# A change to a kernel

A Trainium2 kernel in raw Bass. Each change is traced through the code before it is run; then its result is given, and at the end why.

## The inputs

From the reference program:

~~~python
kernel_name = 'mk_recurrent_d1_jaxref_r4_6f8e87'
~~~

The reference program's inputs, by name, type and shape:

~~~text
L0_attn_x: float32 [4, 512, 512]
L0_attn_w_qkv: float32 [512, 1536]
L0_attn_w_out: float32 [512, 512]
L0_attn_q_gamma: float32 [32]
L0_attn_k_gamma: float32 [32]
L0_ffn_wq_gate: int32 [1408, 512]
L0_ffn_s_gate: float32 [1408]
L0_ffn_wq_up: int32 [1408, 512]
L0_ffn_s_up: float32 [1408]
L0_ffn_wq_down: int32 [512, 1408]
L0_ffn_s_down: float32 [512]
~~~

## The kernel

This version passes the check below. Parts that the changes do not touch are left out, as marked.

~~~python
from contextlib import ExitStack
import numpy as np
import concourse.bass as bass
from concourse import mybir
ALU = mybir.AluOpType
ACT = mybir.ActivationFunctionType
AX = mybir.AxisListType
F32 = mybir.dt.float32
F32R = mybir.dt.float32r
BF16 = mybir.dt.bfloat16
I32 = mybir.dt.int32
B, N, H = 4, 512, 512
# ... lines 13 to 21 left out
MT = HID // P
# ... lines 23 to 27 left out
ST_OPS = [[(0, 0, 512)], [(1, 0, 384), (3, 384, 128)], [(2, 0, 256)]]
# ... lines 29 to 32 left out
NOP = len(ST_OPS)
ST_W = [sum(o[2] for o in ops) for ops in ST_OPS]
ST_AT = [sum(ST_W[:e]) for e in range(NOP)]
UO = HG * NOP
RING = 4
# ... lines 38 to 40 left out
HALVES = 2 * MT
# ... lines 42 to 45 left out
def wait(eng, sem, value):
    if isinstance(value, int) and value <= 0:
        return
    eng.wait_ge(sem, value)
# ... lines 50 to 54 left out
def build(nc, x, w_qkv, w_out, q_gamma, k_gamma, w_gu, s_gate, s_up, w_down, s_down,
          cos_tab, sin_tab, ident, mask_w, s_dram, rd_dram, wg_dram, hf_dram, out):
    top = ExitStack()
    with top:
# ... lines 59 to 118 left out
        wgu = sb("wgu", [P, RING, KT, P], F32R)
# ... lines 120 to 170 left out
        xn_ok, xt_full, xt_hi, xt_lo = sem("xn_ok"), sem("xt_full"), sem("xt_hi"), sem("xt_lo")
        qkv_full, sq_ok, vh_ok, ss_ok, rr_ok = (sem(n) for n in ("qkv_full", "sq_ok", "vh_ok", "ss_ok", "rr_ok"))
        qn_ok, vl_ok, rope_ok, qp_ok = (sem(n) for n in ("qn_ok", "vl_ok", "rope_ok", "qp_ok"))
        th_ok, tl_ok, tq_full, tk_full = (sem(n) for n in ("th_ok", "tl_ok", "tq_full", "tk_full"))
        tq_ev, tk_ev = sem("tq_ev"), sem("tk_ev")
# ... lines 176 to 182 left out
        wi_in, wg_out, wg_in = ([sem(f"{n}{s}") for s in range(k)] for n, k in (("wi_in", 3), ("wg_out", RING), ("wg_in", RING)))
        wgc_ok, sc_in, sc_ok, gu_full = (sem(n) for n in ("wgc_ok", "sc_in", "sc_ok", "gu_full"))
# ... lines 185 to 205 left out
        DOWN_MID = {57: ((0, 0, 2), (0, 2, 4)), 58: ((0, 4, 6), (0, 6, 8))}
        DOWN_AT = {59: ((0, 8, MT), (1, 0, 3)), 60: ((1, 3, 8),),
                   61: ((1, 8, MT), (2, 0, 4)), 62: ((2, 4, 8),), 63: ((2, 8, MT),)}
        LATE_SPLIT = {}
        for b in range(2, B):
            LATE_SPLIT.update({4 * (b - 1) + t: tuple(2 * NC * b + v for v in part)
                               for t, part in ((1, (0, 1, 2)), (2, (3, 4)), (3, (5,)))})
        def halves(c):
            for b in range(B):
                rel = c - 16 * b - FIRST[b]
                if 0 <= rel < len(PER_BEAT[b]):
                    first = HALVES * b + sum(PER_BEAT[b][:rel])
                    return list(range(first, first + PER_BEAT[b][rel]))
            return []
        def half_at(c, index):
            found = halves(c)[index:index + 1]
            return found[0] if found else None
        def there(index, count):
            return not isinstance(index, int) or 0 <= index < count
        SM_A, SM_B, SM_C = [(0,), (0,), (0,), (0,)], [(), (1,), (1,), (2,)], [(), (), (2, 3), (3, 4)]
        SM_T = [(), (), (), (1,)]
        NB = B * G * TB
        def at(c, first):
            d, t = divmod(c - first, 16)
            return (d, t) if t < TB else (0, None)
        def xt_at(c):
            b, k = c // 16 + 1, c % 16
            if b == 1:
                return [(b, 2 * (k - 9)), (b, 2 * (k - 9) + 1)] if k in (9, 10) else []
            return [(b, k - 7)] if 7 <= k <= 10 and b < B else []
        def xt_bank(b, t):
            return GU_PS if b > 1 else (GU_PS if t % 2 else W_PS) if b else FILL_XT[t]
        def columns(b, t, part=0):
            return slice(part * NW, part * NW + NW) if 4 * b + t == B * TB - 1 else slice(0, H)
        def down_bank(t, part=0):
            return LATE_PS[0] if part else DN_PS[t]
        def qkv_bank(n):
            return FILL_QKV[n] if n < len(FILL_QKV) else QKV_PS
        def staged(g, k=0, parts=KT):
            w = 3 * GC if g < G else H
            at = KT * (H + (G - 1 - g) * 3 * GC) if g < G else 0
            return stage[:, at + k * w:at + (k + parts) * w]
        def ln_at(r, c):
# ... lines 249 to 255 stand in the diff
        def on_at(i, g):
            return (on4[:, 0, :], on4[:, 1, :]) if g == 0 and i // G % 2 == 0 else (on_h[:, g, :], on_l[:, g, :])
        def out_at(c):
            d, t = at(c, 23)
            return (d, t) if t is not None and 0 <= d < B - 1 else None
        def late_turn(c):
            return out_at(c) or c <= HALVES // 2 - 3
        def int_at(q):
            return (s_sb[:, 0, :], sdb[:], spare[:, 0:N])[q % 3]
        def load_x(eng, b, t):
            eng.dma_start(xr[:, t, :], x[b, t * P:(t + 1) * P, :]
                          if isinstance(b, int) else
                          x[bass.ds(b, 1), t * P:(t + 1) * P, :].rearrange("o p d -> (o p) d")
                          ).then_inc(x_in[t], 16)
        @block.sync
        def _(sp):
            def load_w(g):
                source = w_qkv[:, g * KT * 3 * GC:(g + 1) * KT * 3 * GC] if g < G else w_out
                sp.dma_start(staged(g), source).then_inc(w_in[g], 16)
            def int_load(q):
                wait(sp, wgc_ok, q - 2)
                sp.dma_start(int_at(q).bitcast(I32), w_gu[q]).then_inc(wi_in[q % 3], 16)
            def scratch_store(q):
                sp.wait_ge(wgc_ok, q + 1)
                sp.dma_start(wg_dram[q], wgu[:, q % RING].rearrange("p k n -> p (k n)").bitcast(F32)
                             ).then_inc(wg_out[q % RING], 16)
            def scratch_load(qq):
                s = qq % RING
                wait(sp, gu_full, qq - RING + 1)
                wait(sp, wg_out[s], 16 * len(range(s, HALVES, RING)))
                sp.dma_start(wgu[:, s].rearrange("p k n -> p (k n)").bitcast(F32), wg_dram[qq % HALVES]
                             ).then_inc(wg_in[s], 16)
            def next_load(qq):
                if qq is not None and HALVES <= qq + RING < HALVES * B:
                    scratch_load(qq + RING)
            def first_batch(qq):
                if qq is not None and qq < HALVES:
                    scratch_store(qq)
                    if qq + 3 < HALVES:
                        int_load(qq + 3)
            def hidden_store(qq):
                if qq is not None and qq % 2:
                    n = qq // 2
# ... lines 299 to 306 left out
            def load_hf(v):
                b, a, (m0, m1) = v // (2 * NC), v // NC % 2, CHUNKS[v % NC]
                raw = hf_raw[2 * (b % 2) + a][:, m0:m1, :]
                src = hf_dram[b, m0:m1, :, a * NW:(a + 1) * NW].rearrange("m p n -> p m n")
                sp.dma_start(raw, src).then_inc(hf_in[v % (2 * NC)], 16)
# ... lines 312 to 349 left out
            def beat(r, c):
# ... lines 351 to 356 left out
                next_load(half_at(c - 1, 1))
# ... lines 358 to 363 left out
                hidden_store(half_at(c - 1, 1))
# ... lines 365 to 374 left out
                first_batch(half_at(c + 1, 0))
                if k == 1 and there((c - 5) // 4, B * G):
                    den_in((c - 5) // 4)
                next_load(half_at(c, 0))
                hidden_store(half_at(c, 0))
                first_batch(half_at(c + 1, 1))
# ... lines 381 to 387 left out
                for m in LOAD_WD.get(c, ()):
                    sp.wait_ge(qkv_full, 52 if m < 6 else 56)
                    load_wd(m)
                for v in LOAD_HF.get(c, ()):
# ... lines 392 to 395 left out
                        sp.wait_ge(st_full, NOP * 60)
                    for a in range(2):
                        sp.wait_ge(hf_out[a], 16 * ((MT * (v // (2 * NC) + 1) + 1 - a) // 2))
                    load_hf(v)
            def fill():
                load_x(sp, 0, 0)
                load_x(sp, 0, 1)
                sp.dma_start(idf[:], ident).then_inc(id_in, 16)
                load_w(0)
                load_x(sp, 0, 2)
                load_x(sp, 0, 3)
                for dst, src in ((ctab, cos_tab), (stab, sin_tab), (gam[:, 0, :], q_gamma.to_broadcast([P, HD])),
                                 (gam[:, 1, :], k_gamma.to_broadcast([P, HD]))):
                    sp.dma_start(dst, src).then_inc(c_in, 16)
                load_w(1)
                for q in range(3):
                    int_load(q)
                sp.dma_start(msk_w[:], mask_w).then_inc(msk_in, 16)
                load_w(2)
                sp.dma_start(sgu[:, 0, :], s_gate).then_inc(sc_in, 16)
                sp.dma_start(sgu[:, 1, :], s_up).then_inc(sc_in, 16)
                load_w(3)
                load_w(G)
                for qq in range(3):
                    first_batch(qq)
                hidden_store(1)
                first_batch(3)
                first_batch(4)
                m0_out(0, 3, 0)
                first_batch(5)
            fill()
            run_beats(sp, beat)
            def load_xs(b, t):
                rows = slice(t * P, (t + 1) * P)
                for a, src in ((0, x), (1, s_dram)):
                    v = src[b, rows, :] if isinstance(b, int) else \
                        src[bass.ds(b, 1), rows, :].rearrange("o p d -> (o p) d")
                    sp.dma_start(xs[:, t, a, :], v).then_inc(xs_in[t], 16)
            def store(b, t, part=0):
                cols = columns(b, t, part)
                sp.wait_ge(res_ok, 4 * b + t + part + 1)
                sp.dma_start(out[b, t * P:(t + 1) * P, cols], res[:, t % 2, cols]).then_inc(r_out[t % 2], 16)
# ... lines 438 to 448 stand in the diff
            for v in range(NC):
                load_hf(4 * NC + v)
            for n in range(B * TB):
                b, t = divmod(n, TB)
                if t == 0 and 0 < b < B - 1:
                    sp.wait_ge(dn_full, 4 * b)
                    for v in range(NC if b == 1 else 0, 2 * NC):
                        load_hf(2 * NC * (b + 1) + v)
                if TB + 2 < n <= 2 * TB + 2:
                    s_store(B - 1, n - TB - 3)
                if n:
                    store(*divmod(n - 1, TB))
                    if n - 1 + TB < B * TB:
                        nb, nt = divmod(n - 1 + TB, TB)
                        if nb == B - 1:
                            wait(sp, s_out[nt % 2], 16 * (2 * (B - 1) + nt // 2 + 2))
                        load_xs(nb, nt)
            store(B - 1, TB - 1)
            store(B - 1, TB - 1, 1)
            for n in range(2):
                sp.wait_ge(r_out[n], 16 * (2 * B + n))
        @block.gpsimd
        def _(pool):
            pool.memset(kst[KS:KS + 1, :, :, :].bitcast(F32), 1.0).then_inc(ones_ok, 1)
            pool.wait_ge(ones_ok, 1)
            pool.memset(half[:], -0.5).then_inc(ones_ok, 1)
            pool.memset(sq[:, :, :, HD:HD + 1], HD * RMS_EPS).then_inc(ones_ok, 1)
            pool.memset(va[:, :, :, :, 2 * HD:VW].bitcast(F32), 1.0).then_inc(ones_ok, 1)
            pool.wait_ge(ones_ok, 4)
            def tables():
                pool.wait_ge(c_in, 16 * 4)
                for a in range(2):
                    def gamma(lo, n):
                        return gam[:, a, lo:lo + n].rearrange("p (o d) -> p o d", o=1).to_broadcast([P, TB, n])
                    pool.tensor_tensor(cg[:, :, a, :], ctab, gamma(0, HD), ALU.mult).then_inc(tab_ok, 1)
                    for lo, hi in ((0, HD // 2), (HD // 2, 0)):
                        pool.tensor_tensor(sg[:, :, a, lo:lo + HD // 2], stab[:, :, lo:lo + HD // 2],
                                           gamma(hi, HD // 2), ALU.mult).then_inc(tab_ok, 1)
                pool.wait_ge(tab_ok, 2 * 3)
            def first_rstd(t):
                s, o = t % 2, t // 2
                pool.wait_ge(ln_v, t + 1)
# ... lines 491 to 524 left out
            def keep_past(j, e):
                pool.wait_ge(pl_ok, NOP * j + e + 1)
                for _, c0, _ in ST_OPS[e]:
                    a = ST_AT[e] + c0
# ... lines 529 to 539 left out
            def beat(r, c):
# ... lines 541 to 552 left out
                if t is not None:
# ... lines 554 to 560 left out
                for g, k in LATE_W.get(c, ()):
# ... lines 562 to 592 left out
        def _(act):
# ... lines 594 to 599 left out
            def xt_high(b, t):
                n = 4 * b + t
                act.wait_ge(xt_full, n + 1)
                if t == 0:
                    wait(act, gu_full, HALVES * b)
                wait(act, qkv_full, 4 * (4 * b - 1) + t + 1)
                act.activation(xnt_h[:, :, t * P:(t + 1) * P], xt_bank(b, t)[:].rearrange("p (k n) -> p k n", k=KT),
                               ACT.Copy).then_inc(xt_hi, 1)
            def square(n, s, v, t):
                act.wait_ge(qkv_full, n + 1)
                wait(act, ss_ok, n - 1)
                act.activation(sq[:, s, :, 0:HD], qkv_bank(n)[:, 0:2 * GC].rearrange("p (h d) -> p h d", d=HD),
                               ACT.Square).then_inc(sq_ok, 1)
                act.activation(va[:, v, t, :, 0:HD],
                               qkv_bank(n)[:, 2 * GC:3 * GC].rearrange("p (h d) -> p h d", d=HD),
                               ACT.Copy).then_inc(vh_ok, 1)
# ... lines 616 to 621 left out
            def q_evac(n, par, t):
# ... lines 623 to 625 left out
                act.activation(qst[0:KS, par, :, t * P:(t + 1) * P],
                               W_PS[0:KS, :].rearrange("p (h n) -> p h n", h=HG), ACT.Copy).then_inc(tq_ev, 1)
            def k_evac(n, par, t):
                act.wait_ge(tk_full, n + 1)
                act.activation(kst[0:KS, par, :, t * P:(t + 1) * P],
                               W_PS[0:KS, :].rearrange("p (h n) -> p h n", h=HG), ACT.Copy).then_inc(tk_ev, 1)
# ... lines 632 to 657 left out
            def gate(qq):
                if qq is None or qq % 2:
                    return
                n = qq // 2
                wait(act, sc_ok, 1)
                act.wait_ge(gu_full, qq + 1)
# ... lines 664 to 666 left out
            def gu_weights(qq):
                if qq is None or qq >= HALVES:
                    return
                s = qq % RING
                act.wait_ge(wi_in[qq % 3], 16 * (qq // 3 + 1))
                wait(act, gu_full, qq - RING + 1)
                wait(act, wg_out[s], 16 * (qq // RING))
                act.activation(wgu[:, s].rearrange("p k n -> p (k n)"), int_at(qq).bitcast(I32),
                               ACT.Copy, bias=-ZERO).then_inc(wgc_ok, 1)
            def high(v):
                b, a, (m0, m1) = v // (2 * NC), v // NC % 2, CHUNKS[v % NC]
                if v == NC:
                    act.wait_ge(gu_full, HALVES * B)
                    act.wait_ge(qkv_full, NB)
                if v == 2 * NC:
                    act.wait_ge(st_full, NOP * NB)
                if v == 3 * NC:
                    act.wait_ge(pv_ok, NOP * NB)
                if b > 1 and v % (2 * NC) == 0:
                    act.wait_ge(dn_full, 4 * (b - 1))
                s = 2 * (b % 2) + a
                act.wait_ge(hf_in[v % (2 * NC)], 16 * (b + 1))
                act.activation(ht_h[s][:, m0:m1, :], hf_raw[s][:, m0:m1, :], ACT.Copy).then_inc(hh_ok, 1)
# ... lines 690 to 694 left out
            def beat(r, c):
# ... lines 696 to 712 left out
                gate(half_at(c - 1, 1))
# ... lines 714 to 728 left out
                gu_weights(half_at(c + 1, 0))
                gate(half_at(c, 0))
                if len(xt_at(c)) == 1:
                    xt_high(*xt_at(c)[0])
                for v in SPLIT_HF.get(c, ()) if c < 59 else ():
                    high(v)
                gu_weights(half_at(c + 1, 1))
# ... lines 736 to 750 left out
                for v in SPLIT_HF.get(c, ()) if c > 58 else ():
                    high(v)
# ... lines 753 to 758 left out
            def first_square(n):
                square(n, n % 2, n // 4, n % 4)
            def fill():
                xt_high(0, 0)
                xt_high(0, 1)
                split_w(0)
                first_square(0)
                xt_high(0, 2)
                first_square(1)
                xt_high(0, 3)
                split_w(1)
                gu_weights(0)
                first_square(2)
                gu_weights(1)
                gu_weights(2)
                t_high(0, 0)
                gate(0)
                first_square(3)
                turned(0)
                t_high(1, 1)
                turned_k(0)
                turned(1)
                first_square(4)
                t_high(2, 0)
                turned_k(1)
                turned(2)
                first_square(5)
                t_high(3, 1)
                turned_k(2)
                gate(2)
                gu_weights(3)
                turned(3)
                t_high(4, 0)
                gu_weights(4)
                turned_k(3)
                split_w(2)
                turned(4)
                first_square(6)
                turned_k(4)
                split_w(3)
                gu_weights(5)
            fill()
            run_beats(act, beat)
# ... lines 802 to 813 stand in the diff
                for v in LATE_SPLIT.get(n, ()):
                    high(v)
                outer(b, t)
                if TB + 1 < n <= 2 * TB + 1:
                    s_evac(B - 1, n - TB - 2, LATE_PS[n - TB - 2])
            outer(B - 1, TB - 1, 1)
        @block.vector
        def _(dve):
            def w_low(g, parts):
                dve.wait_ge(w_hi, g + 1)
                dve.tensor_tensor(wq[:, g, 1, 0:parts, :].rearrange("p k n -> p (k n)"), staged(g, 0, parts),
                                  wq[:, g, 0, 0:parts, :].rearrange("p k n -> p (k n)").bitcast(F32),
                                  ALU.subtract).then_inc(w_lo, 1)
            def ln_stats(b, t):
                n = 4 * b + t
                s, o = t % 2, 0 if b else t // 2
                wait(dve, x_in[t], 16 * (b + 1))
                dve.bn_stats(st6[:, s, 0:6], xr[:, t, :]).then_inc(ln_s, 1)
                dve.wait_ge(ln_s, n + 1)
                dve.tensor_copy(st6[:, s, 6:7], st6[:, s, 0:1])
                dve.bn_aggr(mv[:, s, 2 * o:2 * o + 2], st6[:, s, 0:6]).then_inc(ln_a, 1)
                dve.wait_ge(ln_a, n + 1)
                dve.tensor_scalar(ve[:, s, o:o + 1], mv[:, s, 2 * o + 1:2 * o + 2], LN_EPS, None, ALU.add).then_inc(ln_v, 1)
            def ln_apply(b, t):
                n = 4 * b + t
                s, o = t % 2, 0 if b else t // 2
                dve.wait_ge(ln_r, n + 1)
                dve.tensor_scalar(xr[:, t, :], xr[:, t, :], mv[:, s, 2 * o:2 * o + 1], rstd[:, s, o:o + 1],
                                  ALU.subtract, ALU.mult).then_inc(xn_ok, 1)
            def xt_low(b, t):
                n = 4 * b + t
                dve.wait_ge(xt_hi, n + 1)
                cols = slice(t * P, (t + 1) * P)
                dve.tensor_tensor(xnt_l[:, :, cols], xt_bank(b, t)[:].rearrange("p (k n) -> p k n", k=KT),
                                  xnt_h[:, :, cols].bitcast(F32), ALU.subtract).then_inc(xt_lo, 1)
            def squares(n, s):
                dve.wait_ge(sq_ok, n + 1)
                wait(dve, rr_ok, n - 1)
                dve.tensor_reduce(ss[:, s, :], sq[:, s], AX.X, ALU.add).then_inc(ss_ok, 1)
            def v_low(n, v, t):
                dve.wait_ge(vh_ok, n + 1)
                dve.tensor_tensor(va[:, v, t, :, HD:2 * HD],
                                  qkv_bank(n)[:, 2 * GC:3 * GC].rearrange("p (h d) -> p h d", d=HD),
                                  va[:, v, t, :, 0:HD].bitcast(F32), ALU.subtract).then_inc(vl_ok, 1)
# ... lines 858 to 864 left out
            def rope_sum(n, s):
                dve.wait_ge(rope_ok, n + 1)
                wait(dve, tl_ok, n - 1)
# ... lines 868 to 870 left out
            def t_low(n, s):
                dve.wait_ge(th_ok, n + 1)
                dve.tensor_tensor(tt[:, s, :, 2:5:2, :], qp[:, s, :].rearrange("p (a h d) -> p h a d", a=2, h=HG),
                                  tt[:, s, :, 0:4:3, :].bitcast(F32), ALU.subtract).then_inc(tl_ok, 1)
# ... lines 875 to 910 left out
            def gated(qq):
                if qq is None:
                    return
                n, m = qq // 2, qq // 2 % MT
                dve.wait_ge(gu_full, qq + 1)
                dve.wait_ge(th_gate, n + 1)
                if qq % 2 == 0:
# ... lines 918 to 927 left out
            def scaled(b, t, part=0):
                n, cols = 4 * b + t + part, columns(b, t, part)
                dve.wait_ge(dn_full, n + 1)
                wait(dve, g_ok, n - 1 - part)
                dve.tensor_tensor(yt[:, t % 2, cols], down_bank(t, part)[:, cols], sdb[:, cols], ALU.mult).then_inc(y_ok, 1)
            def low(v):
                s, (m0, m1) = 2 * (v // (2 * NC) % 2) + v // NC % 2, CHUNKS[v % NC]
                dve.wait_ge(hh_ok, v + 1)
                dve.tensor_tensor(ht_l[s][:, m0:m1, :], hf_raw[s][:, m0:m1, :],
                                  ht_h[s][:, m0:m1, :].bitcast(F32), ALU.subtract).then_inc(hl_ok, 1)
            def beat(r, c):
# ... lines 939 to 942 left out
                up = half_at(c - 1, 1) is not None and half_at(c - 1, 1) % 2
                if up:
                    gated(half_at(c - 1, 1))
# ... lines 946 to 949 left out
                if not up:
                    gated(half_at(c - 1, 1))
# ... lines 952 to 975 left out
                gated(half_at(c, 0))
                if len(xt_at(c)) == 1:
                    xt_low(*xt_at(c)[0])
                for v in LOW_HF.get(c, ()) if c < 59 else ():
                    low(v)
# ... lines 981 to 983 left out
                if t is not None:
# ... lines 985 to 989 left out
                if t is not None:
                    ln_apply(b, t)
                for m in LOAD_WD.get(c - 2, ()):
                    wd_weights(m)
                for v in LOW_HF.get(c, ()) if c > 58 else ():
                    low(v)
                if c == 62:
                    dve.wait_ge(sd_in, 16)
                    scaled(0, 0)
# ... lines 999 to 1030 left out
                squares(3, 1)
                first_v(3)
                maxima(0, 0, (0,))
                rope_sum(2, 0)
                squares(4, 0)
                unit_rms(3, 1)
                first_v(4)
                t_low(2, 0)
                gated(1)
                maxima(0, 1, (0,))
                rope_sum(3, 1)
                squares(5, 1)
                unit_rms(4, 0)
                maxima(0, 1, (1,))
                t_low(3, 1)
                maxima(0, 2, (0,))
                rope_sum(4, 0)
                maxima(0, 2, (1,))
                gated(2)
                maxima(0, 2, (2,))
                t_low(4, 0)
                maxima(0, 2, (3,))
                unit_rms(5, 1)
                maxima(0, 3, (0,))
                maxima(0, 3, (1,))
                maxima(0, 3, (2,))
                rope_sum(5, 1)
                maxima(0, 3, (3,))
                maxima(0, 3, (4,))
                first_v(5)
            fill()
            run_beats(dve, beat)
            def finish(b, t, part=0):
                n, cols = 4 * b + t + part, columns(b, t, part)
                s = t % 2
                dve.wait_ge(g_ok, n + 1)
                wait(dve, xs_in[t], 32 * (b + 1))
                wait(dve, r_out[s], 16 * (2 * b + t // 2))
                dve.tensor_tensor(res[:, s, cols], gt[:, s, cols], xs[:, t, 1, cols], ALU.mult).then_inc(sgx_ok, 1)
                dve.wait_ge(sgx_ok, n + 1)
                dve.tensor_tensor(res[:, s, cols], res[:, s, cols], xs[:, t, 0, cols], ALU.add).then_inc(res_ok, 1)
            low(7)
            low(8)
# ... lines 1074 to 1086 stand in the diff
            for n in range(TB + 1, B * TB):
                b, t = divmod(n, TB)
                for v in LATE_SPLIT.get(n, ()):
                    low(v)
                scaled(b, t)
                finish(*divmod(n - 1, TB))
            scaled(B - 1, TB - 1, 1)
            finish(B - 1, TB - 1)
            finish(B - 1, TB - 1, 1)
        @block.tensor
        def _(pe):
            def xn_turn(n_, b, t):
                n = 4 * b + t
                pe.wait_ge(xn_ok, n + 1)
                if b == 0:
                    pass
                elif b > 1:
                    wait(pe, hf_ok, MT * b)
                    wait(pe, xt_lo, n)
                elif t % 2:
                    wait(pe, hf_ok, MT * b)
                    wait(pe, xt_lo, n - 1)
                else:
                    wait(pe, xt_lo, n - 1)
                    wait(pe, tk_ev, n_ + 1)
                for k in range(KT):
                    op = pe.transpose(xt_bank(b, t)[:, k * P:(k + 1) * P], xr[:, t, k * P:(k + 1) * P], idf[:])
                op.then_inc(xt_full, 1)
            def w_split(g):
                pe.wait_ge(w_lo, 1 if g == 0 else 2)
                wait(pe, w_lp, (1, 2, 6, 10)[g])
            def project(r, c, half_):
                n, g, t, s = 16 * r + c, c // 4 % 4, c % 4, c % 2
# ... lines 1120 to 1135 stand in the diff
                for a, (x_, w_, k) in list(enumerate(todo))[half_ * m:half_ * m + m]:
                    if n < 16 and a == 2 * KT:
                        w_split(g)
                    op = pe.matmul(qkv_bank(n)[:, 0:3 * GC], x_[:, k, t * P:(t + 1) * P], wq[:, g, w_, k, :],
                                   start=(a == 0), stop=(a == len(todo) - 1))
                if half_:
# ... lines 1142 to 1149 stand in the diff
                op.then_inc((tq_full, tk_full)[a], 1)
            def scores_t(r, c, e):
                n, par, h = NOP * (16 * r + c) + e, c // 4 % 2, c % 4
                if h < 2 and e == 0:
                    wait(pe, m_in if h else m0_in, 16 * (4 * r + c // 4 + 1))
                wait(pe, p_ok, n - 1)
                bank = ST_PS[(NOP * c + e) % 2]
                for j, c0, w in ST_OPS[e]:
                    op = pe.matmul(bank[:, c0:c0 + w], kst[0:KS + 1, par, h, j * P:(j + 1) * P],
                                   qst[0:KS + 1, par, h, j * P:N], start=True, stop=True)
                op.then_inc(st_full, 1)
            def p_v(r, c, e):
                j_, v, h = 16 * r + c, c // 4 % VR, c % 4
                pe.wait_ge(tri_ok, NOP * j_ + e + 1)
                if e == 0:
# ... lines 1165 to 1171 stand in the diff
                                       start=(j == 0 and part is ph), stop=(j == 2 and part is pl))
                op.then_inc(pv_ok, 1)
            def maxima(r, c, ops):
                n, par, qb, w = 16 * r + c, c // 4 % 2, c % 4, (c % 4 + 1) * P
                for o in ops:
# ... lines 1177 to 1183 stand in the diff
                    if SM_OPS[qb][o] == TURN:
                        wait(pe, sm_ok, sm_count(r, c) + 1)
                        pe.transpose(bank[0:TB, 0:P], mx[:, 0:TB], idf[:]).then_inc(sm_full, 1)
                        continue
                    for a, h in enumerate(SM_OPS[qb][o]):
                        op = pe.matmul(bank[:, a * w:(a + 1) * w], qst[0:KS, par, h, qb * P:(qb + 1) * P],
                                       kst[0:KS, par, h, 0:w], start=True, stop=True)
                    op.then_inc(sm_full, 1)
            def max_turn(r, c):
                wait(pe, sm_ok, sm_count(r, c + 1))
                wait(pe, tk_ev, min(16 * r + c + 2, NB) if isinstance(r, int) else 16 * r + c + 2)
                pe.transpose(W_PS[0:(HG - 1) * TB, 0:P], mx[:, TB:], idf[:]).then_inc(mt_full, 1)
            def out_proj(b, t, part, bank=W_PS):
                if t == 0 and part != 1:
                    wait(pe, onl_ok if part else onh_ok, 4 * b + 4)
                todo = [(a, w_, g) for a, w_ in ((0, wo_h), (0, wo_l), (1, wo_h)) for g in range(G)]
                m = len(todo) // 3
                for a, (o_, w_, g) in list(enumerate(todo))[part * m:part * m + m]:
                    op = pe.matmul(bank[:], on_at(4 * b + g, g)[o_][:, t * P:(t + 1) * P], w_[:, g, :],
# ... lines 1203 to 1220 stand in the diff
                    wait(pe, hf_ok, n)
                todo = [(x_, k) for x_ in (xnt_h, xnt_l) for k in range(KT)]
                for a, (x_, k) in enumerate(todo):
                    op = pe.matmul(GU_PS[:], wgu[:, s, k, :], x_[:, k, :],
                                   start=(a == 0), stop=(a == len(todo) - 1))
                op.then_inc(gu_full, 1)
            def down(b, t, m0=0, m1=MT, part=0):
                n, out_ = 4 * b + t, columns(b, t, part)
                wait(pe, y_ok, n - 3)
                if part:
                    pe.wait_ge(s_ev, 4 * (B - 1) + 1)
                if n == 0 and m0 == 0:
                    pe.wait_ge(sq_ok, NB)
                    pe.wait_ge(vh_ok, NB)
                    pe.wait_ge(vl_ok, NB)
                    pe.wait_ge(qn_ok, NB)
                if n == 1:
                    pe.wait_ge(hf_ok, MT * B)
                if n == 2:
                    pe.wait_ge(sm_ok, SM_UNIT * B * G)
                for m in range(m0, m1):
                    if n == 0:
                        pe.wait_ge(wd_ok, m + 1)
                    if t % 2 == 0 and m % 4 == 0:
                        pe.wait_ge(hl_ok, 2 * NC * b + NC * (t // 2) + m // 4 + 1)
                    s, cols = 2 * (b % 2) + t // 2, slice(t % 2 * P, t % 2 * P + P)
                    pe.matmul(down_bank(t, part)[:, out_], ht_h[s][:, m, cols], wd[:, m, out_], start=(m == 0), stop=False)
                    op = pe.matmul(down_bank(t, part)[:, out_], ht_l[s][:, m, cols], wd[:, m, out_], start=False, stop=(m == MT - 1))
                if m1 == MT:
                    op.then_inc(dn_full, 1)
            def beat(r, c):
                j, k = 16 * r + c, c % 4
                attend, mxs, proj = there(j, NB), there(j + 4, NB), there(j + 7, NB)
                turned, before = there(j + 5, NB), there(j - 1, NB)
                xts = xt_at(c)
                def turn_q():
                    if turned:
                        w_free()
                        if out_at(c):
                            pe.wait_ge(s_ev, 4 * out_at(c)[0] + out_at(c)[1] + 1)
                        for b, t in xts[:1]:
                            if xt_bank(b, t) is W_PS:
                                pe.wait_ge(xt_lo, 4 * b + t + 1)
                        turn(r, c + 5, 0)
                def turn_k():
                    if turned:
                        turn(r, c + 5, 1)
                def w_bank(part):
                    if out_at(c):
                        if part == 0:
                            w_free()
                            wait(pe, tk_ev, min(j + 5, NB))
                        out_proj(*out_at(c), part)
                def w_free():
                    if k == 0 and attend:
                        pe.wait_ge(mt_ok, 4 * r + c // 4 + 1)
                def banks(group):
                    if mxs:
# ... lines 1279 to 1284 stand in the diff
                if attend:
# ... lines 1286 to 1298 stand in the diff
                if len(xts) == 1:
                    xn_turn(j + 4, *xts[0])
                if k == 0:
                    w_bank(0)
                gate_half(half_at(c, 0))
                banks(SM_T)
# ... lines 1305 to 1310 stand in the diff
                    w_bank(2)
                    if proj:
                        project(r, c + 7, 0)
                if c in DOWN_MID:
                    down(0, *DOWN_MID[c][0])
                turn_q()
                if not late_turn(c) and not xts:
                    banks(SM_B)
                if not late_turn(c):
                    if attend:
                        scores_t(r, c, 2)
                    if proj:
                        project(r, c + 7, 0)
                banks(SM_C)
                if not late_turn(c):
                    turn_k()
                if proj:
                    project(r, c + 7, 1)
                if c in DOWN_MID:
                    down(0, *DOWN_MID[c][1])
                if late_turn(c):
                    turn_k()
                gate_half(half_at(c, 1))
                for t, m0, m1 in DOWN_AT.get(c, ()):
                    down(0, t, m0, m1)
                if attend:
                    p_v(r, c, 0)
            def warm(count):
                pe.wait_ge(zero_ok, 1)
                for _ in range(count):
                    pe.matmul(GU_PS[:], pp[:, 0, 0:P], pp[:, 0, 0:N], start=True, stop=True)
            def fill():
                warm(WARM[0])
                pe.wait_ge(id_in, 16)
                xn_turn(0, 0, 0)
                warm(WARM[1])
                xn_turn(0, 0, 1)
                warm(WARM[2])
                project(0, 0, 0)
                project(0, 1, 0)
                project(0, 0, 1)
                xn_turn(0, 0, 2)
                project(0, 1, 1)
                xn_turn(0, 0, 3)
# ... lines 1355 to 1360 stand in the diff
                turn(0, 0, 0)
# ... lines 1362 to 1367 stand in the diff
                turn(0, 1, 0)
                turn(0, 1, 1)
                project(0, 5, 1)
                turn(0, 2, 0)
# ... lines 1372 to 1377 stand in the diff
                turn(0, 3, 0)
                project(0, 6, 0)
                turn(0, 3, 1)
                maxima(0, 2, (2,))
                project(0, 6, 1)
                maxima(0, 2, (3,))
                turn(0, 4, 0)
                maxima(0, 3, (0,))
                maxima(0, 3, (1,))
                turn(0, 4, 1)
# ... lines 1388 to 1393 stand in the diff
            run_beats(pe, beat)
            for n in range(len({t for parts in DOWN_AT.values() for t, _, _ in parts}), B * TB):
                b, t = divmod(n, TB)
                down(b, t, 8 if n == 3 else 0)
                if TB + 1 < n <= 2 * TB + 1:
                    late = n - TB - 2
                    if late == 0:
                        wait(pe, tk_ev, NB)
                        wait(pe, mt_ok, B * G)
                    if late == 1:
                        pe.wait_ge(p_ok, NOP * NB)
                    if late == 3:
                        pe.wait_ge(o_ev, NB)
                    for part in range(3):
                        out_proj(B - 1, late, part, LATE_PS[late])
            down(B - 1, TB - 1, part=1)
def kernel(L0_attn_x, L0_attn_w_qkv, L0_attn_w_out, L0_attn_q_gamma, L0_attn_k_gamma,
           L0_ffn_wq_gate, L0_ffn_s_gate, L0_ffn_wq_up, L0_ffn_s_up, L0_ffn_wq_down, L0_ffn_s_down):
    import ml_dtypes
    import concourse.bacc as bacc
    from concourse.bass_utils import run_bass_kernel_spmd
    def ar(a):
        return np.asarray(a)
    inv = (1.0 / np.float32(THETA) ** (np.arange(0, HD, 2, dtype=np.float32) / np.float32(HD))).astype(np.float32)
    ang = np.arange(N, dtype=np.float32)[:, None] * inv[None, :]
    ang = np.concatenate([ang, ang], -1)
    sign = np.where(np.arange(HD) < HD // 2, -1.0, 1.0)
    root = np.sqrt(float(HD))
    cos_tab = (np.cos(ang.astype(np.float64)) * root).astype(np.float32)
    sin_tab = (np.sin(ang.astype(np.float64)) * sign * root).astype(np.float32)
    tri = np.arange(P)
    arrays = {
        "x": np.ascontiguousarray(ar(L0_attn_x)),
        "w_qkv": np.ascontiguousarray(ar(L0_attn_w_qkv).reshape(KT, P, 3, G, GC).transpose(1, 3, 0, 2, 4)
                                      .reshape(P, G * KT * 3 * GC)),
        "w_out": np.ascontiguousarray(ar(L0_attn_w_out).reshape(KT, P, H).transpose(1, 0, 2)
                                      .reshape(P, KT * H)),
        "q_gamma": ar(L0_attn_q_gamma).reshape(1, HD),
        "k_gamma": ar(L0_attn_k_gamma).reshape(1, HD),
        "w_gu": np.ascontiguousarray(np.stack([ar(w).reshape(MT, P, KT, P).transpose(0, 3, 2, 1)
                                               for w in (L0_ffn_wq_gate, L0_ffn_wq_up)], 1).reshape(HALVES, P, KT * P)),
        "s_gate": np.ascontiguousarray(ar(L0_ffn_s_gate).reshape(MT, P).T),
        "s_up": np.ascontiguousarray(ar(L0_ffn_s_up).reshape(MT, P).T),
# ... lines 1437 to 1449 left out
    wg_dram = nc.dram_tensor("wg_dram", (HALVES, P, KT * P), F32, kind="Internal").ap()
# ... lines 1451 to 1457 left out
~~~

## The check

Each version is built for the chip and then run in the instruction-level simulator with its race detector on. The run must end, and the outputs must be finite and agree with the reference within bounds. A version can fail by a data race, a semaphore race, a deadlock, NaN or inf, wrong values, a read of memory that it has not written, or a refusal by the build. The simulator fills memory that was never written with NaN and refuses most reads of bytes that still belong to an earlier tile.

## Change 1, to the kernel above

~~~diff
--- before.py
+++ after.py
@@ -249,7 +249,7 @@
             b = (c + 4) // 16 + 1
             t = (c + 4) % 16 // 4 if c % 4 == 0 else None
             if b == 1 or c == 0:
-                b, t = 1, {4: 0, 5: 1, 7: 2, 8: 3}.get(c)
+                b, t = 1, {3: 0, 4: 1, 7: 2, 8: 3}.get(c)
             return (b, t) if there(b, B) else (b, None)
         def sm_count(r, c):
             return SM_UNIT * 4 * r + SM_UNIT * (c // 4) + SM_BASE[c % 4]
@@ -438,11 +438,10 @@
             sp.wait_ge(pv_ok, NOP * NB)
             for a in range(2):
                 sp.wait_ge(s_out[a], 16 * (2 * (B - 1) + 1))
+            for v in range(9, 12):
+                load_hf(v)
             den_in(LAST)
-            load_hf(9)
             den_back(LAST)
-            load_hf(10)
-            load_hf(11)
             for t in range(TB):
                 load_xs(0, t)
             sp.wait_ge(dn_full, TB)
@@ -802,12 +801,12 @@
             high(7)
             high(8)
             outer(0, 0)
+            high(9)
+            high(10)
             outer(0, 1)
-            high(9)
+            high(11)
             o_high(LAST, G - 1)
-            high(10)
             outer(0, 2)
-            high(11)
             outer(0, 3)
             for n in range(4, B * TB):
                 b, t = divmod(n, TB)
@@ -1074,13 +1073,13 @@
             recip(LAST)
             scaled(0, 1)
             low(9)
+            low(10)
             scaled(0, 2)
+            low(11)
+            scaled(0, 3)
             o_low(LAST, G - 1)
-            low(10)
-            scaled(0, 3)
             finish(0, 0)
             finish(0, 1)
-            low(11)
             scaled(1, 0)
             finish(0, 2)
             finish(0, 3)
@@ -1120,16 +1119,14 @@
                 if half_ == 0:
                     if g == 0:
                         b = r + c // 16
-                        pe.wait_ge(xt_hi, 4 * b + t + 1)
                         pe.wait_ge(xt_lo, 4 * b + t + 1)
                     if n < 16:
                         pe.wait_ge(w_hi, g + 1)
                     used = n if n > 5 else n - 3
                     if n == 6:
                         used = 5
-                    wait(pe, sq_ok, used)
-                    wait(pe, vh_ok, used)
-                    wait(pe, vl_ok, used)
+                    if n <= 6:
+                        wait(pe, vl_ok, used)
                     wait(pe, qn_ok, used)
                 todo = [(x_, a, k) for x_, a in ((xnt_h, 0), (xnt_l, 0), (xnt_h, 1)) for k in range(KT)]
                 m = len(todo) // 2
@@ -1142,8 +1139,12 @@
                     op.then_inc(qkv_full, 1)
             def turn(r, c, a):
                 n, s = 16 * r + c, c % 2
-                pe.wait_ge(tl_ok, n + 1)
-                wait(pe, tq_ev if a else tk_ev, n + a)
+                if a:
+                    pe.wait_ge(tq_ev, n + 1)
+                else:
+                    if n <= RING:
+                        wait(pe, tk_ev, n)
+                    pe.wait_ge(tl_ok, n + 1)
                 for h in range(HG):
                     op = pe.transpose(W_PS[0:KS, h * P:(h + 1) * P].bitcast(F32R),
                                       tt[:, s, h, 3 * a:3 * a + 3, :].rearrange("p c d -> p (c d)"), idr[:])
@@ -1165,7 +1166,7 @@
                     wait(pe, o_ev, j_)
                     if h == 0:
                         wait(pe, vl_ok, j_ + 4)
-                for j, c0, w in ST_OPS[e]:
+                for j, c0, w in ST_OPS[e][::-1]:
                     a = ST_AT[e] + c0
                     for part in (ph, pl):
                         op = pe.matmul(PV_PS[0:VW, j * P:N], va[:, v, j, h, :], part[:, a:a + w],
@@ -1177,7 +1178,6 @@
                     if o >= len(SM_OPS[qb]):
                         continue
                     if o == 0:
-                        pe.wait_ge(tq_ev, n + 1)
                         pe.wait_ge(tk_ev, n + 1)
                     wait(pe, sm_ok, sm_count(r, c) + o - 1)
                     bank = X_PS[(sm_count(0, c) + o) % 2]
@@ -1203,18 +1203,21 @@
                                    start=(a == 0), stop=(a == len(todo) - 1))
                 if part == 2:
                     op.then_inc(wo_full, 1)
+            def weights_there(qq):
+                if qq is None:
+                    return
+                b, q, s = qq // HALVES, qq % HALVES, qq % RING
+                if b == 0:
+                    pe.wait_ge(wgc_ok, q + 1)
+                else:
+                    wait(pe, wg_in[s], 16 * len([v for v in range(HALVES, qq + 1) if v % RING == s]))
             def gate_half(qq):
                 if qq is None:
                     return
                 b, q = divmod(qq, HALVES)
                 s, n = qq % RING, qq // 2
                 if q == 0:
-                    wait(pe, xt_hi, 4 * b + 4)
                     wait(pe, xt_lo, 4 * b + 4)
-                if b == 0:
-                    pe.wait_ge(wgc_ok, q + 1)
-                else:
-                    wait(pe, wg_in[s], 16 * len([v for v in range(HALVES, qq + 1) if v % RING == s]))
                 if q % 2:
                     pe.wait_ge(ga_ok, n + 1)
                 else:
@@ -1279,6 +1282,7 @@
                         maxima(r, c + 4, group[k])
                 if attend:
                     scores_t(r, c, 0)
+                weights_there(half_at(c, 0))
                 if len(xts) == 2:
                     for b, t in xts:
                         xn_turn(j + 4, b, t)
@@ -1286,13 +1290,14 @@
                     scores_t(r, c, 1)
                 if k == 0 and c >= 0 and there(j + 3, NB):
                     max_turn(r, c + 3)
+                if before:
+                    if c == NB:
+                        down(0, 3, 0, 4)
+                    p_v(r, c - 1, 1)
                 banks(SM_A)
                 if k:
                     w_bank(0)
                 if before:
-                    if c == NB:
-                        down(0, 3, 0, 4)
-                    p_v(r, c - 1, 1)
                     if c == NB:
                         down(0, 3, 4, 8)
                     p_v(r, c - 1, 2)
@@ -1305,6 +1310,7 @@
                 if late_turn(c) or xts:
                     banks(SM_B)
                 w_bank(1)
+                weights_there(half_at(c, 1))
                 if late_turn(c):
                     if attend:
                         scores_t(r, c, 2)
@@ -1355,6 +1361,7 @@
                 project(0, 2, 0)
                 project(0, 2, 1)
                 project(0, 3, 0)
+                weights_there(0)
                 gate_half(0)
                 project(0, 3, 1)
                 pe.wait_ge(idr_ok, 1)
@@ -1362,6 +1369,7 @@
                 project(0, 4, 0)
                 project(0, 5, 0)
                 turn(0, 0, 1)
+                weights_there(1)
                 gate_half(1)
                 project(0, 4, 1)
                 maxima(0, 0, (0,))
@@ -1372,6 +1380,7 @@
                 maxima(0, 1, (0,))
                 maxima(0, 1, (1,))
                 turn(0, 2, 1)
+                weights_there(2)
                 gate_half(2)
                 maxima(0, 2, (0,))
                 maxima(0, 2, (1,))
@@ -1388,6 +1397,7 @@
                 maxima(0, 3, (2,))
                 maxima(0, 3, (3,))
                 maxima(0, 3, (4,))
+                weights_there(3)
                 gate_half(3)
                 pe.wait_ge(ones_ok, 4)
             fill()
~~~

### Trace

1. The hunks in order.
 - `ln_at`: batch 1's layer-norm beats go from 4,5,7,8 to 3,4,7,8 (`xr`, `st6`, `mv`, `ve`, `ln_*`, `xn_ok`).
 - Sync tail: `load_hf(9..11)` now all precede `den_in(LAST)` (`hf_raw[3]`, `hf_in`).
 - Scalar tail: `high(9)` and `high(10)` move ahead of `outer(0, 1)`, `high(10)` and `high(11)` ahead of `o_high(LAST, G - 1)`.
 - Vector tail: `low(10)`, `low(11)` and `scaled(0, 3)` move ahead of `o_low`.
 - `project`: the `xt_hi`, `sq_ok` and `vh_ok` waits go, and `vl_ok` stays only for n <= 6.
 - `turn`: a=1 waits only on `tq_ev`; a=0 waits on `tk_ev` only for n <= 4, then on `tl_ok`.
 - `p_v`: `ST_OPS[e]` is reversed.
 - `maxima`: the `tq_ev` wait goes.
 - `weights_there` takes over the `wgc_ok`/`wg_in` waits from `gate_half`, which also loses `xt_hi`.
 - `beat`: `p_v(r, c - 1, 1)` and `down(0, 3, 0, 4)` move before `banks(SM_A)`; `weights_there` calls are added. The fill gets four such calls.

2. `ln_at`. For c=3, b=(7)//16+1=1 and t=0; for c=4, t=1. `xt_at(9)` gives t=0,1 and `xt_at(10)` gives t=2,3, so normalisation still precedes the transposes. Stat slots are t%2: beat 3 uses slot 0, beat 4 slot 1, beat 7 slot 0 again. `ln_apply` and `ln_stats` share the Vector queue and carry counts n+1 = 5,6,7,8 in unchanged order. Does x arrive? `wait(dve, x_in[t], 16 * (b + 1))` guards the bytes. The beat issuing `load_x(1, 0)` is left out, and nothing printed shows a hang.

3. `xt_hi` removed. `xt_low` does `dve.wait_ge(xt_hi, n + 1)` before incrementing `xt_lo`, so `xt_lo >= n+1` carries `xt_hi >= n+1`. This holds in `project` and in `gate_half` (4b+4).

4. `project`, Square reads. `squares` waits `sq_ok, n + 1`, then increments `ss_ok`. The chain through `rr_ok` to `qn_ok` is partly left out, but `qn_ok` is the normalised value and needs the rstd made from `ss`. So `qn_ok` carries `sq_ok`.

5. `project`, V reads of the QKV bank. For n=3,4,5 the used counts are 0,1,2; for n=6 it is 5. `wait(pe, vl_ok, used)` stays there, and `v_low` waits `vh_ok`, which closes those. The fill needs that wait, since it has `unit_rms(3, 1)` before `first_v(3)`.
 For n=7 (beat 0) the bank last held n=6, whose V part is read by the Scalar copy and `v_low(6)`. The fill ends with `first_v(5)`, so `v_low(6)` falls in Vector beat 0, in lines left out. If `v_low(n)` stands before `unit_rms(n)` there, `qn_ok` covers it through in-order Vector completion; if after, the write races. `p_v` at h=0 gives only `vl_ok` j_+4, and that is three short. The cutoff at 6 coincides exactly with the last tile whose used count (5) stays within the fill's `first_v` ordering. The place remains open, with no printed contradiction.

6. `turn`, a=1. `turn(n, 0)` always precedes `turn(n, 1)` on the Tensor queue (fill: 0,0,0 then 0,0,1; beat: `turn_q` then `turn_k`), and a=0 has waited `tl_ok` n+1. `tq_ev` n+1 is the former `n + a` value. Closed.

7. `turn`, a=0, n>4: W_PS must be free of `k_evac(n-1)`, meaning `tk_ev >= n`. Beat c runs `turn(c + 5, 0)`, with n=c+5. Earlier in that beat `banks(SM_A)` runs `maxima(r, c + 4, (0,))`, as every SM_A entry holds 0. Its `pe.wait_ge(tk_ev, n + 1)` is `tk_ev >= c+5`. Beat 0: turn 5, maxima 4, value 5. Beat 30: turn 35, value 35. Beat 58: turn 63, value 63. If turn is in range, c+4 < 64 too. Fill: turn 4 keeps `tk_ev >= 4`. Other W_PS uses keep `w_free`, `s_ev` and `xt_lo`. Covered.

8. `maxima` without `tq_ev`. `tk_ev` n+1 comes from `k_evac(n)`, after `tk_full` n+1, after `turn(n, 1)`, which waited `tq_ev` n+1. The chain supplies `qst`.

9. `p_v` reversed. Only e=1 has two entries: j=3 on columns 384:512, then j=1 on 128:512. `start` needs j==0, which is e=0 over all 512 columns, so bits are set; `stop` belongs to j=2 in e=2. Both operands sit behind `tri_ok` NOP*j_+2, and va[3] at h=0 behind `vl_ok` j_+4. The sum is reordered only.

10. `p_v(c-1, 1)` before `banks(SM_A)`. Could its `tri_ok` producer stand behind a reduction that needs SM_A of beat c? Scores e=1 of c-1 were issued early in Tensor beat c-1, and e=2 only late. The Vector order of the low parts against the reduction of sm_full is left out. A cycle would need the e=1 remainder delayed into beat c behind that reduction; the printed lines do not show it. At c=64 `mxs` is false and k=0, so `down(0, 3, 0, 4)` keeps its neighbours.

11. `weights_there`. Each gate half in beats and fill has one matching call before it. First batch: Scalar issues `gu_weights(half_at(c + 1, 0))` and `(…, 1)` in beat c, so weights for Tensor beat c are queued in Scalar beat c-1. Their `gu_full` qq-3 means half qq-4, at latest in beat c-2 at two per beat. Later batches: half X is loaded by `next_load(X-4)`; X=half(c,0) goes out by sync beat c-2, and X=half(c,1) by sync beat c-1. None needs Tensor work after the new wait point.

12. Tail cycle check, with NC=3. Vector: `scaled(0,1)`, low 9,10, `scaled(0,2)` (g_ok 1), low 11, `scaled(0,3)` (g_ok 2), `o_low`. Scalar: `outer(0,0)` gives g_ok 1, high 9,10, `outer(0,1)` needs y_ok 2, already given before low(9), and gives g_ok 2; then high 11 and `o_high`. `outer(0,2)` follows and `finish(0,0)` comes after `o_low`, with `o_high` before it. Tensor n=6 needs `hl_ok` 10..12 and y_ok 3, all available. No cycle.

13. Tail aliasing. `high(9)` waits `pv_ok` NOP*NB for slot 3, and sync waits the same before the loads. Batch 1's `hf_dram` rows were covered by the `hf_out` wait for the earlier loads of batch 1. Whether `hf_raw[3]` or `ht_*[3]` share bytes with the last head's buffers is left out; `low(10)` before `o_low` would matter only then.

14. Weighing. Every printed removed wait but `vl_ok` at n > 6, left open in step 5, is restored by a transitive chain; the narrow guard n <= RING matches the place where the chain starts. The riskiest access is the QKV_PS write at n>6 after `v_low`, which rests on `qn_ok` and an unseen Vector order; next come the slot-3 bytes in the tail and the earlier `p_v`. The forecast is a pass, with a race as the leading alternative.

Verdict before the run: it passes the check (chance of passing: 73 in 100).

### Result

The version passed the check.

## Why change 1 passed

A near version failed with a data race:

~~~text
PsumBankConflict: PSUM bank conflict (core 0): PE WRITE(bank4) and the earlier Activation READ(bank4) both use PSUM bank 4, partitions 0-31, and nothing orders them: the earlier instruction is Activation instruction #43 and engine PE is only synchronized with Activation instructions through #41.
Prior Instruction I-2237 : ACT Activation wait:S[tk_full]>=4 out=[dt.float32r@kst_set+384:[[4096, 96], [512, 4], [1, 128]]] in=[dt.float32@bank4_set:[[512, 96], [1, 512]], 0, 1, 0] func=ActivationFunctionType.Copy  update:S[tk_ev]++1
[cut]
~~~

From that version to this one:

~~~diff
--- before.py
+++ after.py
@@ -1143,5 +1143,5 @@
                     pe.wait_ge(tq_ev, n + 1)
                 else:
-                    if n < RING:
+                    if n <= RING:
                         wait(pe, tk_ev, n)
                     pe.wait_ge(tl_ok, n + 1)
~~~

The tightest place is the `turn` call with n = 4 in the fill. It writes `W_PS`, which `k_evac(3)` reads. The line that orders them is `if n <= RING: wait(pe, tk_ev, n)`. With RING = 4 it still waits for `tk_ev` 4.

Nothing else printed in the fill supplies that value. Before `turn(0, 4, 0)` the highest value of `tk_ev` waited for is 3, by `maxima(0, 2, (0,))` and by `turn(0, 3, 0)`. `maxima(0, 3, (0,))`, which waits for 4, comes after. From n = 5 on the guard is not needed: `banks(SM_A)` in beat c runs `maxima(r, c + 4, ...)` with o = 0, waiting `tk_ev` c + 5, and `turn(r, c + 5, 0)` follows.

The near version had `if n < RING`, so n = 4 lost its wait. The message names the Activation read of bank4 with `wait:S[tk_full]>=4` and `update:S[tk_ev]++1`, which is `k_evac(3)`. PE was synchronized only through #41, while the read is #43. The PE instruction is not named; it is likely `turn(0, 4, 0)`.

The rule comes from the message and the PSUM skill page: two engines on one bank and quadrant must be ordered.

On a chip. No chip run of this version is shown, and a pass in the simulator leaves that open.

The trace in hindsight. The forecast was right. Step 7 decided it: it carries n > 4 by `maxima` and keeps "turn 4" under the retained wait.

Step 5 is false twice. It says the fill "has `unit_rms(3, 1)` before `first_v(3)`"; `first_v(3)` stands first, and it is `unit_rms(5, 1)` that precedes `first_v(5)`. It says `vl_ok` j_+4 "is three short"; before `project(r, c + 7, 0)` the newest `p_v` has j_ = c - 1, giving at best c + 3 (where its h is 0) against c + 7, so at least four short.

Steps 2, 4, 5, 10, 11 and 13 rested partly on left-out lines. The pass settles, for the simulator, the open doubts about `v_low`, the earlier `p_v` and the tail buffers.

To carry over. When a wait is dropped because another wait that the same engine has issued before it implies it, find the first index from which on the implying wait is always already issued, and check that the guard covers every index below it, the boundary included.
